# A change to a kernel

A Trainium2 kernel in Tile for eight cores. Each change is traced through the code before it is run; then its result is given, and at the end why.

## The inputs

From the reference program:

~~~python
kernel_name = 'mk_adj_preln_d1_adj_512_c73bf2'
_drawn_inputs = setup_float32
def setup_float32(seed: int = 0):
    np.random.seed(seed)
    _w = jnp.asarray
    def _rec_inputs():
        import jax
        import jax.numpy as jnp
        _gk = jax.random.key(0)
        x = -0.0002928 + 1 * jax.random.normal(jax.random.fold_in(_gk, 1), (16, 1024, 512), jnp.float32)
        _w = (1.0 + jnp.arange(1024, dtype=jnp.float32)) ** -0.5
        _w = _w / _w.mean()
        _pij = jnp.clip(0.0078125 * _w[:, None] * _w[None, :], 0.0, 1.0)
        _a = jax.random.uniform(jax.random.fold_in(_gk, 2), (1024, 1024)) < _pij
        _a = jnp.logical_or(_a, jnp.eye(1024, dtype=bool))
        _af = _a.astype(jnp.float32)
        adj = _af
        return x, adj
    x, adj = _rec_inputs()
    def _L0_gnn_setup():
        import jax, jax.numpy as jnp
        import numpy as np
        B, N, D = (4, 2048, 512)
        H, HD = (8, 64)
        key = jax.random.key(0)
        ks = jax.random.split(key, 6)
        x = jax.random.normal(ks[0], (B, N, D), dtype=jnp.float32)
        adj = (jax.random.uniform(ks[1], (N, N)) < 0.1).astype(jnp.float32)
        adj = jnp.maximum(adj, jnp.eye(N, dtype=jnp.float32))
        s = 0.02
        Wq = jax.random.normal(ks[2], (D, H * HD), dtype=jnp.float32) * s
        Wk = jax.random.normal(ks[3], (D, H * HD), dtype=jnp.float32) * s
        Wv = jax.random.normal(ks[4], (D, H * HD), dtype=jnp.float32) * s
        bq = jnp.zeros((H * HD,), dtype=jnp.float32)
        bk = jnp.zeros((H * HD,), dtype=jnp.float32)
        bv = jnp.zeros((H * HD,), dtype=jnp.float32)
        return {'x': x, 'adj': adj, 'Wq': Wq, 'bq': bq, 'Wk': Wk, 'bk': bk, 'Wv': Wv, 'bv': bv}
    _L0_gnn_all = _L0_gnn_setup()
    _L0_gnn_in = {k: v for k, v in _L0_gnn_all.items() if k in ('Wq', 'bq', 'Wk', 'bk', 'Wv', 'bv', )}
    del _L0_gnn_all
    return {
        "x": x,
        "adj": adj,
        "L0_gnn_Wq": _L0_gnn_in["Wq"],
        "L0_gnn_bq": _L0_gnn_in["bq"],
        "L0_gnn_Wk": _L0_gnn_in["Wk"],
        "L0_gnn_bk": _L0_gnn_in["bk"],
        "L0_gnn_Wv": _L0_gnn_in["Wv"],
        "L0_gnn_bv": _L0_gnn_in["bv"],
    }
def setup_float32(seed=0):
    import zlib
    import numpy as np
    out = dict(_drawn_inputs(seed))
    spreads = {'L0_gnn_bq': (0.0, 0.8), 'L0_gnn_bk': (0.0, 0.8), 'L0_gnn_bv': (0.0, 0.1)}
    factors = {'L0_gnn_Wq': 7.476, 'L0_gnn_Wk': 6.99}
    for name, (base, spread) in spreads.items():
        noise = np.random.default_rng([zlib.crc32(name.encode()), seed]).standard_normal(out[name].shape)
        drawn = base * np.exp(spread * noise) if base else spread * noise
        out[name] = jnp.asarray(drawn.astype(out[name].dtype))
    for name, factor in factors.items():
        out[name] = (out[name] * factor).astype(out[name].dtype)
    return out
def setup_inputs():
    return {k: jnp.asarray(v).astype(jnp.bfloat16) for k, v in setup_float32(0).items()}
~~~

## The kernel

This version passes the check below.

~~~python
import concourse.bass as bass
import concourse.tile as tile
from concourse import mybir
from concourse.masks import make_identity
from concourse.libnrt import PhysicalAddress, get_dma_mask_from_physical, logical_to_physical_core_id
ACT = mybir.ActivationFunctionType
ALU = mybir.AluOpType
BF = mybir.dt.bfloat16
F32 = mybir.dt.float32
ET = mybir.EngineType
def input_shard_spec():
    return {}
def kernel(tc, ins, outs):
    nc = tc.nc
    units = [(0, hp, qh * 512, 512) for hp in range(4) for qh in range(2)]
    units += [(1, hp, qh * 512, 512) for qh in range(2) for hp in (0, 1)]
    units += [(1, 2, 0, 512), (1, 3, 0, 256), (1, 3, 256, 256)]
    units += [(1, hp, q0, 256) for q0 in (512, 768) for hp in (2, 3)]
    steps = [(u, i) for u, unit in enumerate(units) for i in range(unit[3] // 128)]
    first_step = [steps.index((u, 0)) for u in range(len(units))]
    pieces = [
        (0, range(0, 8), 0, 256),
        (0, range(0, 8), 256, 256),
        (1, range(0, 4), 0, 256),
        (1, range(4, 8), 0, 256),
        (1, range(0, 2), 256, 256),
        (1, range(2, 4), 256, 256),
        (1, range(4, 6), 256, 256),
        (1, range(6, 7), 256, 256),
        (1, range(7, 8), 256, 256),
    ]
    place = []
    for b, hp, q0, qn in units:
        own = range(q0 // 128, (q0 + qn) // 128)
        hits = []
        for c, (pb, ts, c0, cn) in enumerate(pieces):
            both = [t for t in own if t in ts]
            if pb == b and both and c0 <= hp * 128 < c0 + cn:
                hits.append((c, both[0] - own[0], len(both), both[0] - ts[0], hp * 128 - c0))
        place.append(hits)
    order = [(c, u) for u, hits in enumerate(place) for c, *_ in hits]
    opens = {c: min(u for d, u in order if d == c) for c in range(len(pieces))}
    closes = {c: max(u for d, u in order if d == c) for c in range(len(pieces))}
    with tc.sbuf_pool(name="flags", bufs=1) as fp:
        flags = fp.tile([128, 8], F32, name="flags")
        need = fp.tile([1, 1], mybir.dt.int32, name="need")
        fast_path(tc, ins, outs, units, steps, first_step, pieces, place, opens, closes, flags, need)
        bad = nc.values_load(need[0:1, 0:1], min_val=0, max_val=1)
        with tc.If(bad != 0):
            exact_path(tc, ins, outs)
def fast_path(tc, ins, outs, units, steps, first_step, pieces, place, opens, closes, flags, need):
    nc = tc.nc
    x, adj = ins["x"], ins["adj"]
    wq, wk, wv = ins["L0_gnn_Wq"], ins["L0_gnn_Wk"], ins["L0_gnn_Wv"]
    bq, bk, bv = ins["L0_gnn_bq"], ins["L0_gnn_bk"], ins["L0_gnn_bv"]
    out = outs[0]
    G, npieces = len(steps), len(pieces)
    with (
        tc.sbuf_pool(name="const", bufs=1) as cp,
        tc.sbuf_pool(name="work", bufs=1) as wp,
        tc.psum_pool(name="ps", bufs=1) as pp,
    ):
        lands = [
            nc.dram_tensor(f"land{c}", [8, 128, len(ts) * cn], BF, kind="Internal")[:]
            for c, (_, ts, _, cn) in enumerate(pieces[:4])
        ]
        xs = cp.tile([128, 16, 512], BF, name="xs")
        wq_s = cp.tile([128, 4, 512], BF, name="wq_s")
        wk_s = cp.tile([128, 4, 512], BF, name="wk_s")
        wv_s = cp.tile([128, 4, 512], BF, name="wv_s")
        bqk = cp.tile([128, 2, 4], BF, name="bqk")
        bv_s = cp.tile([128, 512], BF, name="bv_s")
        ident = cp.tile([128, 128], BF, name="ident")
        neghalf = cp.tile([128, 4], F32, name="neghalf")
        bqk32 = cp.tile([128, 2, 4], F32, name="bqk32")
        hT = [cp.tile([128, 8, 4, 128], BF, name=f"hT{b}") for b in range(2)]
        hn0 = cp.tile([128, 8, 512], BF, name="hn0")
        hn1 = cp.tile([128, 8, 512], BF, name="hn1")
        land4 = cp.tile([128, 8, 512], BF, name="land4")
        QT = [cp.tile([128, 4, 1024], BF, name=f"QT{b}") for b in range(2)]
        KT = [cp.tile([128, 4, 1024], BF, name=f"KT{b}") for b in range(2)]
        V = [cp.tile([128, 8, 8, 65], BF, name=f"V{b}") for b in range(2)]
        maskT = cp.tile([128, 8, 1024], BF, name="maskT")
        sum_all = cp.tile([128, 128], F32, name="sum_all")
        mv = cp.tile([128, 16, 2], F32, name="mv")
        rstd = cp.tile([128, 16], F32, name="rstd")
        lands = [a.rearrange("r p f -> p r f") for a in lands]
        lands += [land4[:], hT[0][:].rearrange("p t d q -> p t (d q)"), hn1[:]]
        lands += [hn0[:, 4 * k : 4 * k + 4, :].rearrange("p t (h f) -> p (t h) f", h=2) for k in range(2)]
        pid = nc.sync.partition_id()
        xv = x.rearrange("b (t p) d -> p (b t) d", p=128)[:, bass.ds(pid * 16, 16), :]
        wqv = wq.rearrange("(k p) n -> p k n", p=128)
        nc.scalar.dma_start(out=wq_s[:, 0:2, :], in_=wqv[:, 0:2, :])
        for t in range(4):
            nc.sync.dma_start(out=xs[:, t, :], in_=xv[:, t, :])
        nc.scalar.dma_start(out=wq_s[:, 2:4, :], in_=wqv[:, 2:4, :])
        nc.sync.dma_start(out=wk_s[:], in_=wk.rearrange("(k p) n -> p k n", p=128))
        nc.sync.dma_start(out=xs[:, 4:6, :], in_=xv[:, 4:6, :])
        nc.sync.dma_start(out=xs[:, 6:8, :], in_=xv[:, 6:8, :])
        nc.sync.dma_start(out=wv_s[:], in_=wv.rearrange("(k p) n -> p k n", p=128))
        nc.sync.dma_start_transpose(out=maskT[:, :, 0:512], in_=adj[0:512, :])
        nc.sync.dma_start_transpose(out=maskT[:, :, 512:1024], in_=adj[512:1024, :])
        for t in range(8, 16, 4):
            nc.sync.dma_start(out=xs[:, t : t + 4, :], in_=xv[:, t : t + 4, :])
        warm = cp.tile([128, 512], BF, name="warm")
        nc.vector.memset(warm[:], 0.0)
        nc.vector.memset(flags[:], 1.0)
        with tc.manual_schedule(engines={ET.Pool}):
            make_identity(nc, ident[:])
            nc.gpsimd.memset(neghalf[:], -0.5)
            with nc.allow_non_contiguous_dma("bias"):
                nc.gpsimd.dma_start(out=bqk[:, 0, :], in_=bq.rearrange("(h p) -> p h", p=128))
                nc.gpsimd.dma_start(out=bqk[:, 1, :], in_=bk.rearrange("(h p) -> p h", p=128))
        def ln_stats(ts):
            sts = []
            for n, t in enumerate(ts):
                st = wp.tile([128, 6], F32, name="st", bufs=4)
                sts.append(st)
                nc.vector.bn_stats(out=st[:], in_=xs[:, t, :])
                if n:
                    nc.vector.bn_aggr(out=mv[:, t - 1, :], in_=sts[n - 1][:])
            nc.vector.bn_aggr(out=mv[:, ts[-1], :], in_=sts[-1][:])
        def ln_rstd(ts):
            r, n = rstd[:, ts[0] : ts[-1] + 1], len(ts)
            nc.gpsimd.tensor_scalar(
                out=r, in0=mv[:, ts[0] : ts[-1] + 1, 1], scalar1=1e-5, scalar2=1.0, op0=ALU.add, op1=ALU.mult
            )
            nc.gpsimd.tensor_tensor(out=r, in0=r, in1=neghalf[:, :n], op=ALU.pow)
        def psum(tag, shape, dt):
            return pp.tile(shape, dt, name="f_" + tag, tag="S" if tag == "S" else "FP", bufs=3 if tag == "S" else 2)
        def ln_norm(t, hn):
            nc.vector.tensor_scalar(
                out=hn, in0=xs[:, t, :], scalar1=mv[:, t, 0:1], scalar2=rstd[:, t : t + 1],
                op0=ALU.subtract, op1=ALU.mult,
            )
        def ln_turn(tag, t, hn, eng):
            ps = psum(tag, [128, 4, 128], BF)
            for d in range(4):
                nc.tensor.transpose(ps[:, d, :], hn[:, d * 128 : (d + 1) * 128], ident[:])
            relu(hT[0][:, t, :, :], ps[:], eng)
        def relu(dst, src, eng):
            if eng:
                nc.scalar.activation(dst, src, ACT.Relu)
            else:
                nc.vector.tensor_scalar(out=dst, in0=src, scalar1=0.0, scalar2=None, op0=ALU.max)
        def qk_tile(ps, which, t):
            w = wq_s if which == 0 else wk_s
            for d in range(4):
                nc.tensor.matmul(
                    ps[:, t * 128 : (t + 1) * 128], lhsT=w[:, d, 0:128], rhs=hT[0][:, t, d, :],
                    start=(t == 0 and d == 0), stop=(t == 3 and d == 3), skip_group_check=True,
                )
        def mask_ne(half, k0, n):
            m = maskT[:, k0 : k0 + n, half * 512 : (half + 1) * 512]
            nc.vector.tensor_scalar(out=m, in0=m, scalar1=0.0, scalar2=None, op0=ALU.not_equal)
        def bias_residual(t):
            nc.gpsimd.tensor_tensor(out=xs[:, t, :], in0=xs[:, t, :], in1=bv_s[:], op=ALU.add)
        def f_qk(tag, b, which, hp, half, eng=0):
            w = wq_s if which == 0 else wk_s
            ps = psum(tag, [128, 512], F32)
            for d in range(4):
                nc.tensor.matmul(
                    ps[:], lhsT=w[:, d, hp * 128 : (hp + 1) * 128], rhs=hT[b][:, 4 * half : 4 * half + 4, d, :],
                    start=(d == 0), stop=(d == 3),
                )
                if d == 1:
                    yield
            qk_out(ps, b, which, hp, half, eng)
        def qk_out(ps, b, which, hp, half, eng):
            dsl = (QT[b] if which == 0 else KT[b])[:, hp, half * 512 : (half + 1) * 512]
            if eng:
                nc.scalar.activation(dsl, ps[:], ACT.Identity, bias=bqk32[:, which, hp : hp + 1])
            else:
                nc.vector.tensor_scalar(
                    out=dsl, in0=ps[:], scalar1=bqk32[:, which, hp : hp + 1], scalar2=None, op0=ALU.add
                )
        def v_mms(ps, b, kt, ds=range(4)):
            for d in ds:
                nc.tensor.matmul(ps, lhsT=hT[b][:, kt, d, :], rhs=wv_s[:, d, :], start=(d == 0), stop=(d == 3))
        def v_out(ps, b, kt, eng):
            src = ps.rearrange("p (h d) -> p h d", h=8)
            if eng:
                nc.scalar.activation(V[b][:, kt, :, 0:64], src, ACT.Copy)
            else:
                nc.vector.tensor_copy(V[b][:, kt, :, 0:64], src)
        def f_v(tag, b, kt, eng=0):
            ps = psum(tag, [128, 512], F32)
            v_mms(ps[:], b, kt, (0, 1))
            yield
            v_mms(ps[:], b, kt, (2, 3))
            v_out(ps[:], b, kt, eng)
        P, pvt = {}, {}
        def s_step(g):
            u, i = steps[g]
            b, hp, q0, qn = units[u]
            P[(u, i)] = wp.tile([128, 2, 2, 512], BF, name="P", bufs=13)
            tiles = []
            n = 512 // qn
            for r in range(2):
                ps = psum("S", [128, 2, 512], F32)
                for k in range(n):
                    kt = (2 * i + r) * n + k
                    for j in range(2):
                        nc.tensor.matmul(
                            ps[:, j, k * qn : (k + 1) * qn],
                            lhsT=KT[b][64 * j : 64 * j + 64, hp, kt * 128 : (kt + 1) * 128],
                            rhs=QT[b][64 * j : 64 * j + 64, hp, q0 : q0 + qn],
                            start=(k == 0), stop=(k == n - 1), skip_group_check=True,
                        )
                tiles.append(ps)
            return tiles
        def exp_step(g, tiles, r):
            nc.scalar.activation(P[steps[g]][:, r, :, :], tiles[r][:], ACT.Exp, scale=0.125)
        def s_exp(g):
            tiles = s_step(g)
            for r in range(2):
                exp_step(g, tiles, r)
        def mask_half(g, r, rows=slice(0, 256), heads=range(2), eng=None):
            u, i = steps[g]
            b, hp, q0, qn = units[u]
            k0, n = (2 * i + r) * 2, rows.stop - rows.start
            h0, nh = heads[0], len(heads)
            m = maskT[:, k0 : k0 + 2, q0 + rows.start : q0 + rows.stop].unsqueeze(1).broadcast_to([128, nh, 2, n])
            p = P[(u, i)][:, r, h0 : h0 + nh].rearrange("p j (k q) -> p j k q", k=2)[:, :, :, rows]
            (eng or nc.vector).tensor_tensor(out=p, in0=p, in1=m, op=ALU.mult)
        def mask_step(g):
            u, i = steps[g]
            b, hp, q0, qn = units[u]
            Pt = P[(u, i)]
            if qn == 512:
                m = maskT[:, 2 * i : 2 * i + 2, q0 : q0 + qn].unsqueeze(2).broadcast_to([128, 2, 2, 512])
                nc.vector.tensor_tensor(out=Pt[:], in0=Pt[:], in1=m, op=ALU.mult)
                return
            if g == G - 1:
                mask_half(g, 0)
                for k in range(2):
                    mask_half(g, 1, slice(128 * k, 128 * k + 128))
            elif g >= G - 6:
                mask_half(g, 0)
                mask_half(g, 1, heads=[0])
                mask_half(g, 1, heads=[1], eng=nc.gpsimd)
            else:
                mask_half(g, 0)
                mask_half(g, 1)
        def pv_step(n, tag):
            u, i = steps[n]
            b, hp, q0, qn = units[u]
            if qn == 512:
                j, half = divmod(i, 2)
                work = [(kt, j) for kt in range(4 * half, 4 * half + 4)]
                begin, end = half == 0, half == 1
            else:
                work = [(kt, j) for kt in range(4 * i, 4 * i + 4) for j in range(2)]
                begin, end = i == 0, i == 1
            if u == len(units) - 1:
                if begin:
                    pvt[u] = [psum("S", [128, 2, 65], F32) for _ in range(2)]
                for qt in range(2):
                    for m, (kt, j) in enumerate(work):
                        nc.tensor.matmul(
                            pvt[u][qt][:, j, :],
                            lhsT=P[(u, kt // 4)][:, kt // 2 % 2, j, kt % 2 * 256 + qt * 128 : kt % 2 * 256 + (qt + 1) * 128],
                            rhs=V[b][:, kt, 2 * hp + j, :], start=(begin and m == 0), stop=(end and m == len(work) - 1),
                            skip_group_check=True,
                        )
                    if end:
                        last_half(pvt[u][qt], qt)
                return
            if begin:
                pvt[u] = psum(tag, [128, 4, 65], F32)
            pv, w, nq = pvt[u], 512 // qn, qn // 128
            for m, (kt, j) in enumerate(work):
                Pt, r, k = P[(u, kt // (2 * w))], kt // w % 2, kt % w
                for qt in range(nq):
                    nc.tensor.matmul(
                        pv[:, qt if w == 1 else j * nq + qt, :],
                        lhsT=Pt[:, r, j, k * qn + qt * 128 : k * qn + (qt + 1) * 128],
                        rhs=V[b][:, kt, 2 * hp + j, :],
                        start=(begin and m == 0 and qt == 0), stop=(end and m == len(work) - 1 and qt == nq - 1),
                        skip_group_check=True,
                    )
            if end:
                epilogue(u, j if qn == 512 else None)
        tmps, stages, nrec = {}, {}, [0]
        def epilogue(u, j):
            b, hp, q0, qn = units[u]
            pv, nq = pvt[u], qn // 128
            if not j:
                tmps[u] = wp.tile([128, nq, 128], BF, name=f"tmp{nq}", bufs=2)
            tmp = tmps[u]
            sums = sum_all[:, nrec[0] : nrec[0] + 4]
            nrec[0] += 4
            nc.vector.tensor_scalar(out=sums, in0=pv[:, :, 64], scalar1=2.0**-110, scalar2=None, op0=ALU.max)
            rec = wp.tile([128, 4], F32, name="rec", bufs=2)
            nc.vector.reciprocal(out=rec[:], in_=sums)
            dst = tmp[:].rearrange("p t (j d) -> p j t d", j=2) if j is None else tmp[:, :, 64 * j : 64 * j + 64]
            src, rb = pv[:, :, 0:64], rec[:].unsqueeze(2).broadcast_to([128, 4, 64])
            if j is None:
                src, rb = (a.rearrange("p (j t) d -> p j t d", j=2) for a in (src, rb))
            nc.vector.tensor_tensor(out=dst, in0=src, in1=rb, op=ALU.mult)
            if j != 0:
                t0 = b * 8 + q0 // 128
                for c, r0, n, s0, c0 in place[u]:
                    nc.gpsimd.tensor_tensor(
                        out=stage(u, c)[:, s0 : s0 + n, c0 : c0 + 128], in0=tmp[:, r0 : r0 + n, :],
                        in1=xs[:, t0 + r0 : t0 + r0 + n, hp * 128 : (hp + 1) * 128], op=ALU.add,
                    )
                    if u == closes[c]:
                        send(c)
        def stage(u, c):
            if u == opens[c]:
                _, ts, _, cn = pieces[c]
                stages[c] = wp.tile([128, len(ts), cn], BF, name=f"stg{len(ts)}", bufs=3 if len(ts) == 2 else 2)
            return stages[c]
        def last_half(pv, k):
            b, hp, q0, _ = units[-1]
            c, r0, _, _, c0 = place[-1][k]
            sums = sum_all[:, nrec[0] : nrec[0] + 2]
            nrec[0] += 2
            nc.vector.tensor_scalar(out=sums, in0=pv[:, :, 64], scalar1=2.0**-110, scalar2=None, op0=ALU.max)
            rec = wp.tile([128, 2], F32, name="rec2", bufs=2)
            nc.vector.reciprocal(out=rec[:], in_=sums)
            t, d0 = b * 8 + q0 // 128 + r0, hp * 128
            for j in range(2):
                nc.vector.scalar_tensor_tensor(
                    out=stages[c][:, 0, c0 + 64 * j : c0 + 64 * j + 64], in0=pv[:, j, 0:64], scalar=rec[:, j : j + 1],
                    in1=xs[:, t, d0 + 64 * j : d0 + 64 * j + 64], op0=ALU.mult, op1=ALU.add,
                )
            send(c)
        outv = out.rearrange("(r b) (t p) d -> p r b t d", b=2, p=128)
        def engines8(ps, pd):
            mask = get_dma_mask_from_physical(ps, pd)
            picked = [e for e in range(16) if mask >> e & 1][-8:]
            return sum(1 << e for e in picked)
        def send(c):
            b, ts, c0, cn = pieces[c]
            n = len(ts)
            cols = slice(c0, c0 + cn)
            last = c == npieces - 1
            for arm in tc.SwitchCoreId([ET.Pool, ET.SP] + ([ET.Activation] if last else [])):
                rank = arm.logical % 8
                if rank == 0:
                    if c == 0:
                        cc.wait_entry_barrier(synchronizes=lands + [flags[:]])
                    nc.sync.dma_start(out=outv[:, 0, b, ts[0] : ts[-1] + 1, cols], in_=stages[c][:])
                    cc.wait_inc(cc.sems[c], 56, acquire=[lands[c]])
                    landv = lands[c].rearrange("p r (t d) -> p r t d", t=n)
                    for t in range(n):
                        (nc.scalar if last and t % 2 else nc.sync).dma_start(
                            out=outv[:, 1:8, b, ts[t], cols], in_=landv[:, 1:8, t, :]
                        )
                else:
                    dst = logical_to_physical_core_id(arm.logical - rank, arm.node_id_4, trn_type="TRN2")
                    pa = PhysicalAddress.from_phys(dst, node_id=arm.node_id_4)
                    cc.remote_dma(
                        lands[c][:, rank, :], stages[c][:].rearrange("p t d -> p (t d)"), remote_sem=cc.sems[c],
                        pid=pa.pnc, routing_id=pa.rid, dma_engine_mask=engines8(arm.pa.phys, dst),
                    )
        proj, seen = [], set()
        for u, (b, hp, q0, qn) in enumerate(units):
            g0, qh = first_step[u], q0 // 512
            for key, due in (((b, 0, hp, qh), g0 - 1), ((b, 1, hp, 0), g0 - 1), ((b, 1, hp, 1), g0 + (1 if qn == 512 else 0))):
                if key not in seen and u:
                    proj.append((due, f_qk) + key)
                seen.add(key)
        proj.insert(0, (1, f_qk, 0, 1, 0, 1))
        for b in range(2):
            for kt in range(0 if b else 2, 8):
                proj.append((32 * b + 7.5 + (0.7 if kt > 3 else 0), f_v, b, kt))
        proj.sort(key=lambda p: p[0])
        proj = proj[1:]
        plan = {g: [[], []] for g in range(G + 3)}
        nf = 0
        for g in range(2, G):
            want = 3 * (g - 1) if g <= 8 else 21 + 1.52 * (g - 8) if g <= 40 else 69.64 + 1.1 * (g - 40)
            if g <= 8:
                take = max(0, int(want) - nf)
            elif nf % 2:
                take = 1
            else:
                take = 2 if want >= nf + 1.5 else int(want >= nf + 0.5)
            take = min(take, 2 * len(proj) - nf)
            plan[g][0] += range(nf, nf + take)
            nf += take
        for n in range(G):
            plan[n + 8 - sum(n >= m for m in (33, 39, 45, 51, 57, 59))][1].append(n)
        active = [None]
        on_act = set()
        for g in range(2, G):
            for n in plan[g][0]:
                if n % 2 and n // 2 % 2:
                    on_act.add(n // 2)
        def do_fill(g, n):
            _, fn, *args = proj[n // 2]
            if n % 2 == 0:
                tag = "PV" if g < 8 and n // 2 % 2 else "F"
                active[0] = fn(tag, *args, int(n // 2 in on_act))
                next(active[0])
            else:
                for _ in active[0]:
                    pass
        def do_pv(n):
            pv_step(n, "F" if n >= G - 8 and steps[n][0] % 2 else "PV")
        def safe(dst, c0, c1):
            r = sum_all[:, c0:c1]
            lo = wp.tile([128, c1 - c0], F32, name=f"lo{c0}")
            nc.vector.tensor_scalar(out=lo[:], in0=r, scalar1=2.0**-100, scalar2=None, op0=ALU.is_ge)
            nc.vector.scalar_tensor_tensor(out=lo[:], in0=r, scalar=2.0**100, in1=lo[:], op0=ALU.is_le, op1=ALU.mult)
            nc.vector.tensor_reduce(out=dst, in_=lo[:], axis=mybir.AxisListType.X, op=ALU.min)
        def whole(gen):
            for _ in gen:
                pass
        def bn(t):
            st = wp.tile([128, 6], F32, name="st", bufs=4)
            nc.vector.bn_stats(out=st[:], in_=xs[:, t, :])
            return st
        def aggr(t, st):
            nc.vector.bn_aggr(out=mv[:, t, :], in_=st[:])
        with tc.manual_schedule(engines={ET.PE, ET.Activation, ET.DVE, ET.Pool}):
            wps = psum("F", [128, 512], F32)
            for n in range(21):
                nc.tensor.matmul(wps[:], lhsT=warm[:, 0:128], rhs=warm[:], start=True, stop=True)
            ln_stats([0, 1])
            ln_stats([2, 3])
            ln_rstd([0, 1])
            nc.gpsimd.tensor_copy(bqk32[:], bqk[:])
            ln_rstd([2, 3])
            nc.gpsimd.dma_start(out=bv_s[:], in_=bv.rearrange("(o n) -> o n", o=1).broadcast_to([128, 512]))
            hns = [hn0[:, t, :] for t in range(8)]
            for t in range(4):
                ln_norm(t, hns[t])
            qps = psum("F", [128, 512], F32)
            kps = psum("PV", [128, 512], F32)
            for t in range(3):
                ln_turn("S", t, hns[t], int(t < 2))
            qk_tile(qps, 0, 0)
            qk_tile(kps, 1, 0)
            ln_turn("S", 3, hns[3], 0)
            for t in range(1, 4):
                qk_tile(qps, 0, t)
                qk_tile(kps, 1, t)
            qk_out(qps, 0, 0, 0, 0, 1)
            qk_out(kps, 0, 1, 0, 0, 1)
            ln_stats([4, 5])
            ln_rstd([4, 5])
            ln_stats([6, 7])
            ln_rstd([6, 7])
            for b in range(2):
                nc.gpsimd.memset(V[b][:, :, :, 64:65], 1.0)
            s_exp(0)
            s_exp(1)
            def turn2(tag, t):
                ps = psum(tag, [128, 2, 4, 128], BF)
                for r in range(2):
                    for d in range(4):
                        nc.tensor.transpose(ps[:, r, d, :], hns[t + r][:, d * 128 : (d + 1) * 128], ident[:])
                return ps
            for t in range(4, 8):
                ln_norm(t, hns[t])
            ps45 = turn2("F", 4)
            ps67 = turn2("PV", 6)
            relu(hT[0][:, 4:6, :, :], ps45[:], 0)
            relu(hT[0][:, 6:8, :, :], ps67[:], 0)
            vps = psum("S", [128, 2, 512], F32)
            v_mms(vps[:, 0, :], 0, 0)
            v_out(vps[:, 0, :], 0, 0, 1)
            whole(f_qk("F", 0, 1, 0, 1, 0))
            v_mms(vps[:, 1, :], 0, 1)
            v_out(vps[:, 1, :], 0, 1, 1)
            mask_ne(0, 0, 8)
            mask_step(0)
            cc = None
            for g in range(2, G + 1):
                fills, pvs = plan[g]
                if g < G:
                    tiles = s_step(g)
                    exp_step(g, tiles, 0)
                odd = bool(fills) and fills[0] % 2 == 1
                if g <= 8:
                    first = fills[:1]
                else:
                    first = fills if odd or len(fills) == 2 else []
                if odd:
                    mask_step(g - 1)
                    do_fill(g, first[0])
                if g < G:
                    exp_step(g, tiles, 1)
                if not odd:
                    if g < G:
                        mask_step(g - 1)
                    for n in first:
                        do_fill(g, n)
                if g == G - 1:
                    mask_step(g)
                for n in pvs:
                    do_pv(n)
                for n in fills[len(first) :]:
                    do_fill(g, n)
                if g in (2, 13):
                    for t in range(4):
                        bias_residual(t + (4 if g > 2 else 0))
                if g == 4:
                    mask_ne(1, 0, 8)
                if 4 <= g < 12:
                    ln_stats([g + 4])
                    if g % 2:
                        ln_rstd([g + 3, g + 4])
                        for t in (g + 3, g + 4):
                            h = hn1[:, t - 8, :]
                            nc.gpsimd.tensor_scalar(
                                out=h, in0=xs[:, t, :], scalar1=mv[:, t, 0:1], scalar2=rstd[:, t : t + 1],
                                op0=ALU.subtract, op1=ALU.mult,
                            )
                            nc.gpsimd.tensor_scalar(out=h, in0=h, scalar1=0.0, scalar2=None, op0=ALU.max)
                if g in (8, 12):
                    t0 = g - 8
                    nc.sync.dma_start_transpose(
                        out=hT[1][:, t0 : t0 + 4, :, :].rearrange("p t d q -> p (t d) q"),
                        in_=hn1[:, t0 : t0 + 4, :].rearrange("p t d -> p (t d)"),
                    )
                if 16 <= g < 24:
                    bias_residual(g - 8)
                if g == 21:
                    ctx = tc.collective(replica_groups=[list(range(8))], shared_outs=lands + [flags[:]], sems=npieces + 1)
                    cc = ctx.__enter__()
            flags_mine = cp.tile([128, 2], F32, name="flags_mine")
            for g in range(G + 1, G + 3):
                for n in plan[g][1]:
                    do_pv(n)
                if g == G + 1:
                    safe(flags_mine[:, 0:1], 0, 120)
            safe(flags_mine[:, 1:2], 120, 128)
            mine = cp.tile([128, 1], F32, name="mine")
            nc.vector.tensor_tensor(out=mine[:], in0=flags_mine[:, 0:1], in1=flags_mine[:, 1:2], op=ALU.mult)
            for arm in tc.SwitchCoreId([ET.Pool]):
                rank = arm.logical % 8
                if rank == 0:
                    cc.wait_inc(cc.sems[npieces], 56, acquire=[flags[:]])
                    nc.gpsimd.tensor_copy(flags[:, 0:1], mine[:])
                else:
                    dst = logical_to_physical_core_id(arm.logical - rank, arm.node_id_4, trn_type="TRN2")
                    pa = PhysicalAddress.from_phys(dst, node_id=arm.node_id_4)
                    cc.remote_dma(
                        flags[:, rank : rank + 1], mine[:], remote_sem=cc.sems[npieces],
                        pid=pa.pnc, routing_id=pa.rid, dma_engine_mask=engines8(arm.pa.phys, dst),
                    )
            worst = cp.tile([128, 1], F32, name="worst")
            nc.vector.tensor_reduce(out=worst[:], in_=flags[:], axis=mybir.AxisListType.X, op=ALU.min)
            ones = cp.tile([128, 1], F32, name="ones")
            nc.vector.memset(ones[:], 1.0)
            nps = psum("F", [1, 1], F32)
            nc.tensor.matmul(nps[:], lhsT=worst[:], rhs=ones[:], start=True, stop=True)
            nc.vector.tensor_scalar(out=need[:], in0=nps[:], scalar1=127.5, scalar2=None, op0=ALU.is_lt)
        ctx.__exit__(None, None, None)
def exact_path(tc, ins, outs):
    nc = tc.nc
    x, adj, out = ins["x"], ins["adj"], outs[0]
    with (
        tc.sbuf_pool(name="ex", bufs=1) as cp,
        tc.sbuf_pool(name="ew", bufs=2) as wp,
        tc.psum_pool(name="ep", bufs=1) as pp,
    ):
        ident = cp.tile([128, 128], F32, name="eident")
        make_identity(nc, ident[:])
        identb = cp.tile([128, 128], BF, name="eidentb")
        nc.vector.tensor_copy(identb[:], ident[:])
        neghalf = cp.tile([128, 8], F32, name="eneghalf")
        nc.vector.memset(neghalf[:], -0.5)
        w, bias = [], []
        for k in "qkv":
            wb = cp.tile([128, 4, 512], BF, name=f"ewb{k}")
            nc.sync.dma_start(out=wb[:], in_=ins[f"L0_gnn_W{k}"].rearrange("(k p) n -> p k n", p=128))
            wf = cp.tile([128, 4, 512], F32, name=f"ew{k}")
            nc.vector.tensor_copy(wf[:], wb[:])
            w.append(wf)
            bb = cp.tile([128, 512], BF, name=f"eb{k}")
            nc.sync.dma_start(
                out=bb[:], in_=ins[f"L0_gnn_b{k}"].rearrange("(o n) -> o n", o=1).broadcast_to([128, 512])
            )
            bias.append(bb)
        adj_s = cp.tile([128, 8, 1024], BF, name="eadj")
        nc.sync.dma_start(out=adj_s[:], in_=adj.rearrange("(t p) k -> p t k", p=128))
        hidden = cp.tile([128, 8, 1024], F32, name="ehidden")
        nc.vector.tensor_scalar(
            out=hidden[:], in0=adj_s[:], scalar1=0.0, scalar2=-1.0e9, op0=ALU.is_equal, op1=ALU.mult
        )
        with tc.For_i(0, 16, 1) as b:
            xb = cp.tile([128, 8, 512], BF, name="exb")
            xd = x[bass.ds(b, 1), :, :].rearrange("o (t p) d -> p (o t) d", p=128)
            od = out[bass.ds(b, 1), :, :].rearrange("o (t p) d -> p (o t) d", p=128)
            nc.sync.dma_start(out=xb[:], in_=xd)
            hT = cp.tile([128, 4, 128], F32, name="ehT")
            QKT = [cp.tile([128, 4, 1024], F32, name=f"eT{i}") for i in range(2)]
            V = cp.tile([128, 8, 512], BF, name="eV")
            res = cp.tile([128, 8, 512], BF, name="eres")
            def flip(src, dst):
                ps = pp.tile([128, 4, 128], F32, name="etp")
                for d in range(4):
                    nc.tensor.transpose(ps[:, d, :], src[:, d * 128 : (d + 1) * 128], ident[:])
                nc.vector.tensor_copy(dst, ps[:])
            def row(a, t):
                return a[:, bass.ds(t, 1), :].rearrange("p o d -> p (o d)")
            with tc.For_i(0, 8, 1) as t:
                xt = row(xb, t)
                st = wp.tile([128, 6], F32, name="est")
                mv = wp.tile([128, 2], F32, name="emv")
                nc.vector.bn_stats(out=st[:], in_=xt)
                nc.vector.bn_aggr(out=mv[:], in_=st[:])
                r = wp.tile([128, 1], F32, name="er")
                nc.gpsimd.tensor_scalar(out=r[:], in0=mv[:, 1:2], scalar1=1e-5, scalar2=1.0, op0=ALU.add, op1=ALU.mult)
                nc.gpsimd.tensor_tensor(out=r[:], in0=r[:], in1=neghalf[:, 0:1], op=ALU.pow)
                h = wp.tile([128, 512], F32, name="eh")
                nc.vector.tensor_scalar(
                    out=h[:], in0=xt, scalar1=mv[:, 0:1], scalar2=r[:], op0=ALU.subtract, op1=ALU.mult
                )
                nc.vector.tensor_scalar(out=h[:], in0=h[:], scalar1=0.0, scalar2=None, op0=ALU.max)
                flip(h, hT[:])
                for i in range(3):
                    ps = pp.tile([128, 512], F32, name="eps")
                    for d in range(4):
                        nc.tensor.matmul(ps[:], lhsT=hT[:, d, :], rhs=w[i][:, d, :], start=(d == 0), stop=(d == 3))
                    if i == 2:
                        nc.vector.tensor_tensor(out=row(V, t), in0=ps[:], in1=bias[i][:], op=ALU.add)
                    else:
                        y = wp.tile([128, 512], F32, name="ey")
                        nc.vector.tensor_tensor(out=y[:], in0=ps[:], in1=bias[i][:], op=ALU.add)
                        flip(y, QKT[i][:, :, bass.ds(t * 128, 128)])
            with tc.For_i(0, 8, 1) as t:
                hid, xt, res_t = row(hidden, t), row(xb, t), row(res, t)
                with tc.For_i(0, 4, 1) as hp:
                    qh = wp.tile([128, 128], F32, name="eqh")
                    nc.vector.tensor_copy(qh[:], QKT[0][:, bass.ds(hp, 1), bass.ds(t * 128, 128)].rearrange("p o q -> p (o q)"))
                    kh = wp.tile([128, 1024], F32, name="ekh")
                    nc.vector.tensor_copy(kh[:], row(QKT[1], hp))
                    for j in range(2):
                        rows, cols = slice(64 * j, 64 * j + 64), bass.ds(hp * 128 + 64 * j, 64)
                        ps = pp.tile([128, 2, 512], F32, name="esc")
                        for half in range(2):
                            nc.tensor.matmul(
                                ps[:, half, :], lhsT=qh[rows, :], rhs=kh[rows, half * 512 : (half + 1) * 512],
                                start=True, stop=True,
                            )
                        sc = wp.tile([128, 1024], F32, name="es")
                        nc.vector.scalar_tensor_tensor(
                            out=sc[:], in0=ps[:].rearrange("p a b -> p (a b)"), scalar=0.125, in1=hid,
                            op0=ALU.mult, op1=ALU.add,
                        )
                        m = wp.tile([128, 1], F32, name="em")
                        nc.vector.tensor_reduce(out=m[:], in_=sc[:], axis=mybir.AxisListType.X, op=ALU.max)
                        nc.vector.tensor_scalar(out=m[:], in0=m[:], scalar1=-1.0, scalar2=None, op0=ALU.mult)
                        p = wp.tile([128, 1024], BF, name="ep")
                        total = wp.tile([128, 1], F32, name="etot")
                        nc.scalar.activation(p[:], sc[:], ACT.Exp, bias=m[:], accum_out=total[:])
                        pT = wp.tile([128, 8, 128], BF, name="epT")
                        pps = pp.tile([128, 8, 128], BF, name="epp")
                        for k in range(8):
                            nc.tensor.transpose(pps[:, k, :], p[:, k * 128 : (k + 1) * 128], identb[:])
                        nc.vector.tensor_copy(pT[:], pps[:])
                        ops = pp.tile([128, 64], F32, name="eo")
                        for k in range(8):
                            nc.tensor.matmul(ops[:], lhsT=pT[:, k, :], rhs=V[:, k, cols], start=(k == 0), stop=(k == 7))
                        nc.vector.reciprocal(out=total[:], in_=total[:])
                        nc.vector.scalar_tensor_tensor(
                            out=res_t[:, cols], in0=ops[:], scalar=total[:, 0:1], in1=xt[:, cols],
                            op0=ALU.mult, op1=ALU.add,
                        )
            nc.sync.dma_start(out=od, in_=res[:])
~~~

## The check

Each version is built for the chip and then run in the instruction-level simulator with its race detector on. The run must end, and the outputs must be finite and agree with the reference within bounds. A version can fail by a data race, a semaphore race, a deadlock, NaN or inf, wrong values, a read of memory that it has not written, or a refusal by the build. The simulator fills memory that was never written with NaN and refuses most reads of bytes that still belong to an earlier tile. Tile gives a tile its slot at its first write; tiles of one tag take their slots in the order in which the code first writes them, while other ready work may be reordered; a deadlock over slots is found when the kernel is built.

## Change 1, to the kernel above

~~~diff
--- before.py
+++ after.py
@@ -388,7 +388,7 @@
         on_act = set()
         for g in range(2, G):
             for n in plan[g][0]:
-                if n % 2 and n // 2 % 2:
+                if n % 2 and (n // 2 % 2 or 9 <= g < 18):
                     on_act.add(n // 2)
         def do_fill(g, n):
             _, fn, *args = proj[n // 2]
@@ -501,19 +501,20 @@
                         bias_residual(t + (4 if g > 2 else 0))
                 if g == 4:
                     mask_ne(1, 0, 8)
-                if 4 <= g < 12:
-                    ln_stats([g + 4])
-                    if g % 2:
-                        ln_rstd([g + 3, g + 4])
-                        for t in (g + 3, g + 4):
-                            h = hn1[:, t - 8, :]
-                            nc.gpsimd.tensor_scalar(
-                                out=h, in0=xs[:, t, :], scalar1=mv[:, t, 0:1], scalar2=rstd[:, t : t + 1],
-                                op0=ALU.subtract, op1=ALU.mult,
-                            )
-                            nc.gpsimd.tensor_scalar(out=h, in0=h, scalar1=0.0, scalar2=None, op0=ALU.max)
-                if g in (8, 12):
-                    t0 = g - 8
+                stats_at = (4, 5, 7, 8, 10, 11, 13, 14)
+                if g in stats_at:
+                    t = 8 + stats_at.index(g)
+                    ln_stats([t])
+                    if t % 2:
+                        ln_rstd([t - 1, t])
+                if g in (6, 9, 12, 15):
+                    for t in (2 * (g // 3) + 4, 2 * (g // 3) + 5):
+                        ln_norm(t, hn1[:, t - 8, :])
+                    for t in (2 * (g // 3) + 4, 2 * (g // 3) + 5):
+                        h = hn1[:, t - 8, :]
+                        nc.gpsimd.tensor_scalar(out=h, in0=h, scalar1=0.0, scalar2=None, op0=ALU.max)
+                if g in (9, 15):
+                    t0 = 4 if g > 9 else 0
                     nc.sync.dma_start_transpose(
                         out=hT[1][:, t0 : t0 + 4, :, :].rearrange("p t d q -> p (t d) q"),
                         in_=hn1[:, t0 : t0 + 4, :].rearrange("p t d -> p (t d)"),
~~~

### Trace

1. The diff, in its order:
   - Hunk 1: the `on_act` test gains `or 9 <= g < 18`. More fills are evacuated from PSUM tag `FP` by ScalarE instead of VectorE, into `QT` or `KT`.
   - Hunk 2a: the block for `4 <= g < 12` goes. Statistics for x tiles 8 to 15 move to `stats_at` trips (`st`, `mv`, `rstd`).
   - Hunk 2b: the normalisation into `hn1` moves from Pool to `ln_norm` (VectorE) at g = 6, 9, 12, 15. Pool keeps the max.
   - Hunk 2c: the two transposes `hn1` -> `hT[1]` move from g = 8, 12 to g = 9, 15.

2. Which fills change engine? The plan itself is untouched. At g = 8 `want` is 21, so nf = 21.
   - g = 9: half 21 ends fill 10, an even fill, so it is newly on ScalarE.
   - g = 10: want 24.04, halves 22, 23, fill 11, already on ScalarE.
   - g = 11: want 25.56, halves 24, 25, fill 12, new.
   - g = 12 and 13: halves 26 and 27, fill 13.
   - g = 14: want 30.12, halves 28, 29, fill 14, new.
   - g = 15: fill 15. g = 16 and 17: halves 32 and 33, fill 16, new.
   - g = 18: fill 17, outside the range but odd. g = 19: halves 36, 37, fill 18, on VectorE.

   So fills 10, 12, 14 and 16 change. `on_act` is complete before `do_fill` reads it, so a fill begun on one trip and ended on the next takes one consistent flag.

3. Are the ScalarE forms legal and equal in value? `qk_out` uses `ACT.Identity` with `bias=bqk32[...]`, an F32 [128,1] slice that Pool wrote with `tensor_copy(bqk32[:], bqk[:])` before the loop. `v_out` uses `ACT.Copy` into `V[..., 0:64]`. The Trainium skill's PSUM page gives ScalarE reads of PSUM; the destination is SBUF bf16. The arithmetic is the same add or copy in fp32, rounded once to bf16. Closed.

4. Can the ScalarE evacuation close a cycle through PSUM slots? `FP` has 2 slots, `S` has 3. Take g = 9, with half 21 odd. The code order is `s_step(9)`, `exp_step(9, tiles, 0)`, `mask_step(8)`, `do_fill`, `exp_step(9, tiles, 1)`. ScalarE therefore holds exp r=0, the evacuation, then exp r=1. The evacuation needs PE matmuls issued after both S tiles of step 9. The second of those S tiles takes a slot released by an exp of step 8, which is ahead on ScalarE. At g = 11 the fill comes after exp r=1, and the next FP allocation on PE waits for an evacuation that itself needs only earlier PE work.

   PSUM tile first writes and last reads stand at the same places in the code as before, and PE, Activation, DVE and Pool keep code order under `manual_schedule`. Every wait points backwards in that order, so no cycle forms.

5. A bank conflict? S takes 3 x 2 banks and FP 2 x 1, eight in all. The evacuation reads a bank whose matmuls have all finished, and the next tile's first write in it waits for the release. ScalarE and VectorE never read the same fill tile. This is clean.

6. Do the new trips cover all tiles? Statistics: g = 4, 5 give t = 8, 9; 7, 8 give 10, 11; 10, 11 give 12, 13; 13, 14 give 14, 15. At each odd t, `ln_rstd([t - 1, t])` follows. Normalisation `2 * (g // 3) + 4`: g = 6 gives 8, 9; g = 9 gives 10, 11; g = 12 gives 12, 13; g = 15 gives 14, 15. Each pair has its `mv` and `rstd` one trip earlier. The index `t - 8` runs 0 to 7 inside `hn1`.

7. Do the transposes read finished rows? At g = 9, `t0 = 4 if g > 9 else 0` gives 0, reading `hn1[:, 0:4]`, tiles 8 to 11; the last of these is maxed in the lines just above. At g = 15, t0 = 4, tiles 12 to 15, again just above. Tile adds the Pool-to-DMA wait. The write at g = 12 goes to rows 4 and 5, disjoint from the first transpose's rows 0 to 3.

8. Is `hT[1]` read before the second transpose in code order? Batch-0 fills: 16 Q/K keys less the 3 of unit 0 is 13, plus V tiles 2 to 7, 6, gives 19 after `proj[1:]`. These are halves 0 to 37, finished at g = 19. Half 38, the first batch-1 fill, comes at g = 20, where want = 39.24. The write at g = 15 precedes it, and each reader waits for the DMA that wrote its rows.

9. New VectorE operand check: `ln_norm` has one tensor input, bf16 SBUF `xs`, with two F32 pointer scalars. The skill's Vector page requires the two scalars to share a dtype, and they do. All start at partition 0, so no quadrant condition arises. Pool's in-place max follows VectorE's write across engines, and Tile places that semaphore. Rounding to bf16 before the max is what the removed Pool code also did.

10. Does `bias_residual` overwrite `xs` before its new reader? Tiles 8 to 15 get the bias at g = 16 to 23; tile 14 at g = 22, after `ln_norm` at g = 15. The g = 13 call touches tiles 4 to 7 only, normalised before the loop. The order holds, with a VectorE-read to Pool-write wait.

11. `hn1` is also landing buffer 6 for remote writes. Does the later transpose run into those? The collective with `shared_outs=lands + ...` opens at g = 21, after g = 15 in the code, and `lands` holds `hn1`, so the readers of `hn1` are finished first. The first `send` follows piece 0's close at step 15, run at g = 23. The skill's DMA page warns of transposes beside remote writes: the g = 15 transpose stands before the collective and every `send` in the code, and Tile serializes transposes against remote-DMA sends. Both loop transposes go out on `nc.sync`, as do the mask ones, so there is a single transposing stream.

12. Other names: `t` is rebound at loop level, but the helpers take it as an argument and no deferred closure reads it. `st` keeps 4 slots with one tile per call. Removing the old block removes only Pool normalise instructions whose consumers moved with them.

13. Weighing: the riskiest access is the g = 15 transpose of `hn1[:, 4:8]`, near both its reader at g = 23 and the remote landing. It closes through the code order, before half 38 and so before its reader, and through `shared_outs=lands + ...`. Indices, engines and slots all held, so the forecast is a pass.

Verdict before the run: it passes the check (chance of passing: 92 in 100).

### Result

The version passed the check.

## Why change 1 passed

A near version read memory that it had not written, or went out of bounds:

~~~text
concourse.bass_interp.WorkerFailure: Worker process crashed during simulation: 1 (exit code 1), 2 (exit code 1), 3 (exit code 1), 4 (exit code 1), 5 (exit code 1), 6 (exit code 1), 7 (exit code 1), 8 (exit code 1)
Worker 1 raised RuntimeError: Attempt to read data for sbuf tensor rstd_131 (id: 31) accessed memory that's uninitialized
(The other workers' errors are in this exception's `raised`, and on stderr.)
~~~

From that version to this one:

~~~diff
--- before.py
+++ after.py
@@ -502,6 +502,7 @@
                 if g == 4:
                     mask_ne(1, 0, 8)
-                if g in (4, 5, 7, 8, 10, 11, 13, 14):
-                    t = 8 + (g - 4) * 2 // 3
+                stats_at = (4, 5, 7, 8, 10, 11, 13, 14)
+                if g in stats_at:
+                    t = 8 + stats_at.index(g)
                     ln_stats([t])
                     if t % 2:
~~~

The version holds because every `rstd` column that `ln_norm` reads has been written first. That rests on `t = 8 + stats_at.index(g)`: trips 4, 5, 7, 8, 10, 11, 13, 14 give t = 8 to 15, so `if t % 2:` is true at g = 5, 8, 11, 14, and `ln_rstd([t - 1, t])` fills a pair one trip before `ln_norm` at g = 6, 9, 12, 15.

The near version computed `8 + (g - 4) * 2 // 3`. Python takes the product, then the floor: the same trips give 8, 8, 10, 10, 12, 12, 14, 14. No t is odd, so `ln_rstd` never runs for tiles 8 to 15, and `mv` of tiles 9, 11, 13, 15 is never written either. Its message, a read of `rstd_131` that is "uninitialized", fits the first such read: likely `ln_norm(8, ...)` at g = 6, since `mv` of tile 8 had already been written at g = 4 and g = 5. The message names the tensor, not the instruction.

The deciding rule is the check's refusal of unwritten memory, shown by the message; the index arithmetic comes from the code. In the kernel before the change, `ln_stats([g + 4])` for g = 4 to 11 covered each tile once, and `if g % 2:` gave every pair its `ln_rstd`.

On a chip. No chip run of this version is shown, and a pass in the simulator leaves that open.

The trace in hindsight. The forecast was right. Step 6 decided it: it ran `stats_at` trip by trip to t = 8 to 15, paired each odd t with `ln_rstd`, and set the pairs against the `ln_norm` trips 6, 9, 12 and 15. Recounts agree: fills 10, 12, 14 and 16 change engine, 19 batch-0 fills end with half 37 at g = 19, half 38 comes at g = 20, and piece 0 closes at step 15, run at g = 23. Step 13 ranked the g = 15 transpose as riskiest; the near run shows that the statistics index was the more fragile place. The pass settles, at the build, the slot order of step 4 and, for the simulator, the landing order of step 11.

To carry over. When statistics are moved to an irregular list of trips, evaluate the trip-to-tile index at every listed trip, and check that any parity test on it still fires for each pair before the first reader.
